# A change to a kernel

A Trainium2 kernel in Tile for eight cores. Each change is traced through the code before it is run; then its result is given, and at the end why.

## The inputs

From the reference program:

~~~python
kernel_name = 'mk_xattn_ffn_d1_seqx_r8_83caf0'
~~~

The reference program's inputs, by name, type and shape, before any split over the cores:

~~~text
x: bfloat16 [32, 64, 512]
ctx_4096: bfloat16 [32, 64, 512]
L0_xattn_Wq: bfloat16 [512, 64]
L0_xattn_Wk: bfloat16 [512, 64]
L0_xattn_Wv: bfloat16 [512, 64]
L0_xattn_Wo: bfloat16 [64, 512]
L0_xattn_bo: bfloat16 [64]
L0_xattn_g: bfloat16 [1, 64, 1]
L0_ffn_U_top: bfloat16 [512, 64]
L0_ffn_S_top: bfloat16 [64]
L0_ffn_Vh_top: bfloat16 [64, 512]
L0_ffn_U_tail: bfloat16 [512, 448]
L0_ffn_S_tail: bfloat16 [448]
L0_ffn_Vh_tail: bfloat16 [448, 512]
L0_ffn_U_tail_r: bfloat16 [512, 4]
L0_ffn_S_tail_r: bfloat16 [4]
L0_ffn_Vh_tail_r: bfloat16 [4, 512]
L0_ffn_alpha: bfloat16 [64]
L0_ffn_beta: bfloat16 [64]
L0_ffn_D: bfloat16 [4]
L0_ffn_R: bfloat16 [4, 4]
L0_ffn_bias: bfloat16 [512]
~~~

## The kernel

This version passes the check below.

~~~python
import concourse.bass as bass
import concourse.tile as tile
from concourse import mybir
from concourse.libnrt import PhysicalAddress
from concourse.replica_groups import get_dma_mask_from_physical, logical_to_physical_core_id
BF = mybir.dt.bfloat16
F32 = mybir.dt.float32
AF = mybir.ActivationFunctionType
ALU = mybir.AluOpType
AX = mybir.AxisListType
ET = mybir.EngineType
ALL = ("core_a", "core_b", "hbm")
def input_shard_spec():
    return {
        "x": (ALL, None, None),
        "ctx_4096": (ALL, None, None),
        "L0_ffn_U_top": (ALL, None),
        "L0_ffn_U_tail": (ALL, None),
        "L0_ffn_U_tail_r": (ALL, None),
    }
def kernel(tc: tile.TileContext, ins: dict, outs: list) -> None:
    nc = tc.nc
    out = outs[0]
    I = {k.replace("L0_xattn_", "").replace("L0_ffn_", ""): v for k, v in ins.items()}
    with (
        nc.allow_low_precision("bf16 intermediates"),
        nc.allow_non_contiguous_dma("small parameter vectors"),
        tc.tile_pool(name="per", bufs=1) as per,
        tc.tile_pool(name="wk", bufs=2) as wkp,
        tc.tile_pool(name="lg", bufs=2, space=bass.MemoryType.PSUM) as lgp,
        tc.tile_pool(name="acc", bufs=2, space=bass.MemoryType.PSUM) as accp,
        tc.tile_pool(name="atp", bufs=1, space=bass.MemoryType.PSUM) as atp,
        tc.tile_pool(name="smp", bufs=1, space=bass.MemoryType.PSUM) as smp,
        tc.manual_schedule(),
    ):
        def T(name, shape, dt=BF):
            return per.tile(shape, dt, name=name)
        def acc(dt=F32, n=512):
            return accp.tile([128, n], dt, name="acc" if dt == F32 else "accb", tag="acc")
        V_, S_, G_, A_, P_ = nc.vector, nc.sync, nc.gpsimd, nc.scalar, nc.tensor
        ctx = [T(f"ctx{P}", [128, 512]) for P in range(2)]
        xin = [T(f"xin{P}", [128, 512]) for P in range(2)]
        wk, wq, wv = (T(n, [128, 4, 64]) for n in ("wk", "wq", "wv"))
        wo = T("wo", [64, 512])
        V = T("V", [128, 4, 512])
        U = T("U", [64, 512])
        Vr = T("Vr", [4, 512])
        Rm = T("Rm", [4, 4])
        sS = T("sS", [128, 4])
        sab = T("sab", [64, 2])
        sr = T("sr", [4, 2])
        g_bc = T("g_bc", [128, 64])
        bo_r = T("bo_r", [1, 64])
        bias_bc = T("bias_bc", [128, 512])
        def pair(t, P):
            return t[2 * P:2 * P + 2, :, :].rearrange("b c n -> (b c) n")
        def rows(w):
            return w[:, :].rearrange("(j p) c -> p j c", p=128)
        ident = T("ident", [128, 128])
        sel2 = T("sel2", [128, 2])
        ones = T("ones", [128, 1])
        one_r = T("one_r", [1, 128])
        c512 = T("c512", [128, 128])
        mhalf = T("mhalf", [128, 8], F32)
        wobd = T("wobd", [128, 4, 2, 64])
        Gbd = T("Gbd", [128, 8, 128])
        warm = T("warm", [128, 512])
        UrT = T("UrT", [4, 64])
        sums = smp.tile([128, 512], F32, name="sums")
        V_.memset(warm[:], 0.0)
        V_.memset(ones[:], 1.0)
        V_.memset(one_r[:], 1.0)
        V_.memset(sel2[:], 0.0)
        V_.memset(sel2[0:64, 0:1], 1.0)
        V_.memset(sel2[64:128, 1:2], 1.0)
        V_.memset(mhalf[:], -0.5)
        V_.memset(c512[:], 1.0 / 512)
        V_.memset(wobd[:], 0.0)
        V_.memset(Gbd[:], 0.0)
        G_.memset(ident[:], 0.0)
        G_.affine_select(out=ident[:], in_=ident[:], compare_op=ALU.not_equal, fill=1.0, base=0, pattern=[[-1, 128]], channel_multiplier=1)
        S_.dma_start(out=wk[:], in_=rows(I["Wk"]))
        A_.dma_start(out=ctx[0][:], in_=pair(I["ctx_4096"], 0))
        S_.dma_start(out=xin[0][:], in_=pair(I["x"], 0))
        A_.dma_start(out=wq[:], in_=rows(I["Wq"]))
        S_.dma_start(out=xin[1][:], in_=pair(I["x"], 1))
        A_.dma_start(out=wo[:], in_=I["Wo"][:, :])
        S_.dma_start(out=wv[:], in_=rows(I["Wv"]))
        A_.dma_start(out=ctx[1][:], in_=pair(I["ctx_4096"], 1))
        G_.dma_start(out=sS[0:64, 0:1], in_=I["S_top"][:].unsqueeze(1))
        G_.dma_start(out=sab[:, 0:1], in_=I["alpha"][:].unsqueeze(1))
        G_.dma_start(out=sab[:, 1:2], in_=I["beta"][:].unsqueeze(1))
        G_.dma_start(out=sS[64:128, 0:1], in_=I["S_tail"][0:64].unsqueeze(1))
        G_.dma_start(out=sS[:, 1:4], in_=I["S_tail"][64:448].rearrange("(j p) -> p j", p=128))
        S_.dma_start(out=U[:, 0:64], in_=I["U_top"][:, :])
        S_.dma_start(out=U[:, 64:512], in_=I["U_tail"][:, :])
        S_.dma_start(out=V[:, 1:4, :], in_=I["Vh_tail"][64:448, :].rearrange("(j p) n -> p j n", p=128))
        S_.dma_start(out=V[0:64, 0, :], in_=I["Vh_top"][:, :])
        S_.dma_start(out=V[64:128, 0, :], in_=I["Vh_tail"][0:64, :])
        S_.dma_start(out=sr[:, 0:1], in_=I["S_tail_r"][:].unsqueeze(1))
        S_.dma_start(out=sr[:, 1:2], in_=I["D"][:].unsqueeze(1))
        S_.dma_start(out=Rm[:], in_=I["R"][:, :])
        S_.dma_start(out=UrT[:], in_=I["U_tail_r"][:, :].rearrange("o r -> r o"))
        S_.dma_start(out=Vr[:], in_=I["Vh_tail_r"][:, :])
        S_.dma_start(out=bo_r[:], in_=I["bo"][:].unsqueeze(0))
        S_.dma_start(out=g_bc[:], in_=I["g"][0, :, 0].partition_broadcast(128))
        S_.dma_start(out=bias_bc[:], in_=I["bias"][:].partition_broadcast(128))
        xn = [T(f"xn{P}", [128, 512]) for P in range(2)]
        xc = [T(f"xc{P}", [128, 512]) for P in range(2)]
        xb = [T(f"xb{P}", [128, 512]) for P in range(2)]
        mv = T("mv", [128, 2, 2], F32)
        vpe = T("vpe", [128, 2], F32)
        rstd1 = T("rstd1", [128, 2], F32)
        def ln1_stats(P):
            st = wkp.tile([128, 6], F32, name="st")
            V_.bn_stats(out=st[:], in_=xin[P][:])
            V_.bn_aggr(out=mv[:, P, :], in_=st[:])
            V_.tensor_scalar(vpe[:, P:P + 1], mv[:, P, 1:2], 1e-5, None, op0=ALU.add)
            G_.tensor_tensor(rstd1[:, P:P + 1], vpe[:, P:P + 1], mhalf[:, 0:1], op=ALU.pow)
        def ln1_apply(P):
            V_.tensor_scalar(xn[P][:], xin[P][:], mv[:, P, 0:1], rstd1[:, P:P + 1], op0=ALU.subtract, op1=ALU.mult)
        def x_side(P):
            G_.tensor_scalar(xc[P][:], xin[P][:], mv[:, P, 0:1], None, op0=ALU.subtract)
            G_.tensor_tensor(xb[P][:], xin[P][:], bias_bc[:], op=ALU.add)
        def transpose_dup(w, name):
            ps = acc(BF)
            for j in range(4):
                for d in range(2):
                    P_.transpose(ps[64 * d:64 * d + 64, j * 128:(j + 1) * 128], w[:, j, :], ident[:])
            t = T(name, [128, 512])
            V_.tensor_copy(t[:], ps[:])
            return t
        def transpose4(src, name):
            ps = acc(BF)
            for c in range(4):
                P_.transpose(ps[:, c * 128:(c + 1) * 128], src[:, c * 128:(c + 1) * 128], ident[:])
            t = T(name, [128, 512])
            V_.tensor_copy(t[:], ps[:])
            return t
        lgt = {}
        et = {}
        def logits(tile_id):
            kind, P, i = tile_id
            ps = lgp.tile([128, 2, 512], F32, name="lg", tag="lg")
            for b in range(2):
                r = slice(64 * b, 64 * b + 64)
                if kind == "k":
                    P_.matmul(ps[:, b, :], lhsT=ctx[P][r, i * 128:(i + 1) * 128], rhs=wkT[r, :], start=True, stop=True)
                else:
                    P_.matmul(ps[:, b, :], lhsT=wqT[r, i * 128:(i + 1) * 128], rhs=xn[P][r, :], start=True, stop=True)
            lgt[tile_id] = ps
        def expo(tile_id):
            kind, P, i = tile_id
            t = T(f"e{kind}{P}{i}", [128, 2, 512])
            A_.activation(t[:], lgt[tile_id][:], AF.Exp)
            et[tile_id] = t
        aps = [None, None]
        AT = [None, None]
        MT = [None, None]
        kinv = T("kinv", [128, 2, 8], F32)
        Rall = T("Rall", [128, 2, 4, 16])
        pn = [[None] * 4 for _ in range(2)]
        def k_acc(P, c):
            if c == 0:
                aps[P] = atp.tile([128, 512], F32, name="aps")
            for b in range(2):
                P_.matmul(aps[P][64 * b:64 * b + 64, :], lhsT=ctxT[P][:, c * 128 + 64 * b:c * 128 + 64 * b + 64], rhs=et["k", P, c][:, b, :], start=(c == 0), stop=(c == 3))
        def k_evict(P):
            t = T(f"AT{P}", [128, 512])
            V_.tensor_copy(t[:], aps[P][:])
            AT[P] = t
        def k_sum(P):
            sps = sums[:, 128 + 8 * P:136 + 8 * P]
            for j in range(4):
                for b in range(2):
                    for c in range(4):
                        P_.matmul(sps[:, j * 2 + b:j * 2 + b + 1], lhsT=et["k", P, c][:, b, j * 128:(j + 1) * 128], rhs=ones[:], start=(c == 0), stop=(c == 3))
            V_.reciprocal(kinv[:, P, :], sps[:, 0:8])
        def make_MT(P):
            mps = acc()
            for h in range(8):
                pr = slice(64 * (h % 2), 64 * (h % 2) + 64)
                P_.matmul(mps[pr, (h // 2) * 128:(h // 2) * 128 + 128], lhsT=AT[P][:, h * 64:(h + 1) * 64], rhs=Gbd[:, h, :], start=True, stop=True)
            t = T(f"MT{P}", [128, 4, 2, 64])
            V_.tensor_tensor(t[:].rearrange("p j b o -> p (j b) o"), mps[:].rearrange("p (k o) -> p k o", o=64), kinv[:, P, :].unsqueeze(2).broadcast_to([128, 8, 64]), op=ALU.mult)
            MT[P] = t
        def q_sum(P, j):
            sps = sums[:, (P * 4 + j) * 16:(P * 4 + j) * 16 + 16]
            for b in range(2):
                for c in range(4):
                    k = (b * 4 + c) * 2
                    P_.matmul(sps[:, k:k + 2], lhsT=et["q", P, j][:, b, c * 128:(c + 1) * 128], rhs=sel2[:], start=True, stop=True)
            V_.reciprocal(Rall[:, P, j, :], sps[:, 0:16])
        def q_norm(P, j):
            bps = accp.tile([128, 2, 512], BF, name="bps", tag="acc")
            for b in range(2):
                for c in range(4):
                    for hp in range(2):
                        k = (b * 4 + c) * 2 + hp
                        P_.transpose(bps[64 * hp:64 * hp + 64, b, c * 128:(c + 1) * 128], Rall[:, P, j, k:k + 1].broadcast_to([128, 64]), ident[:])
            t = T(f"p{P}{j}", [128, 2, 512])
            V_.tensor_tensor(t[:], et["q", P, j][:], bps[:], op=ALU.mult)
            pn[P][j] = t
        fps_ = [None, None]
        def final(P, js):
            if fps_[P] is None:
                fps_[P] = acc()
                P_.matmul(fps_[P][:], lhsT=one_r[:], rhs=bo_r[:].unsqueeze(1).broadcast_to([1, 8, 64]), start=True, stop=False, skip_group_check=True)
            for j in js:
                for c in range(4):
                    for b in range(2):
                        k = c * 128 + b * 64
                        P_.matmul(fps_[P][:, k:k + 64], lhsT=pn[P][j][:, b, c * 128:(c + 1) * 128], rhs=MT[P][:, j, b, :], start=False, stop=(j == 3 and c == 3 and b == 1), skip_group_check=True)
        def k3(t):
            return t.rearrange("p (k o) -> p k o", o=64)
        x2_, at_, sq2_ = [None, None], [None, None], [None, None]
        def tail_a(P, act_sqrt):
            fps = fps_[P]
            sq = wkp.tile([128, 512], BF, name="sq")
            A_.activation(sq[:], fps[:], AF.Square)
            og = wkp.tile([128, 512], BF, name="og")
            V_.tensor_tensor(k3(og[:]), k3(fps[:]), g_bc[:].unsqueeze(1).broadcast_to([128, 8, 64]), op=ALU.mult)
            ss = wkp.tile([128, 8], F32, name="ss")
            V_.tensor_reduce(ss[:], k3(sq[:]), axis=AX.X, op=ALU.add)
            V_.tensor_scalar(ss[:], ss[:], 1e-24, 1.0 / 64, op0=ALU.max, op1=ALU.mult)
            rn = wkp.tile([128, 8], F32, name="rn")
            if act_sqrt:
                sr_ = wkp.tile([128, 8], F32, name="srt")
                A_.activation(sr_[:], ss[:], AF.Sqrt)
                V_.reciprocal(rn[:], sr_[:])
            else:
                G_.tensor_tensor(rn[:], ss[:], mhalf[:], op=ALU.pow)
            at = wkp.tile([128, 512], BF, name="at")
            V_.tensor_tensor(k3(at[:]), k3(og[:]), rn[:].unsqueeze(2).broadcast_to([128, 8, 64]), op=ALU.mult)
            x2 = wkp.tile([128, 512], BF, name="x2")
            V_.tensor_tensor(x2[:], at[:], xT[P][:], op=ALU.add)
            x2_[P], at_[P] = x2, at
        def tail_sq2(P):
            sq2 = wkp.tile([128, 512], BF, name="sq2")
            A_.activation(sq2[:], x2_[P][:], AF.Square)
            sq2_[P] = sq2
        def tail_b(P, act_sqrt):
            x2, at, sq2 = x2_[P], at_[P], sq2_[P]
            zps = acc()
            abps = acc(BF)
            sps = sums[:, 144 + 2 * P:146 + 2 * P]
            for c in range(4):
                cs = slice(c * 128, (c + 1) * 128)
                P_.matmul(zps[:], lhsT=x2[:, cs], rhs=wall[:, :, c * 64:(c + 1) * 64], start=(c == 0), stop=(c == 3))
            for src, k in ((x2, 0), (sq2, 1)):
                for c in range(4):
                    cs = slice(c * 128, (c + 1) * 128)
                    P_.matmul(sps[:, k:k + 1], lhsT=src[:, cs], rhs=ones[:], start=(c == 0), stop=(c == 3))
            for c in range(4):
                cs = slice(c * 128, (c + 1) * 128)
                P_.transpose(abps[:, cs], at[:, cs], ident[:])
            ms = wkp.tile([128, 2], F32, name="ms")
            V_.tensor_scalar(ms[:], sps[:, 0:2], 1.0 / 512, None, op0=ALU.mult)
            nv = wkp.tile([128, 1], F32, name="nv")
            V_.scalar_tensor_tensor(nv[:], ms[:, 0:1], ms[:, 0:1], ms[:, 1:2], op0=ALU.mult, op1=ALU.subtract)
            rs = wkp.tile([128, 1], F32, name="rs")
            vv = wkp.tile([128, 1], F32, name="vv")
            if act_sqrt:
                V_.tensor_scalar(nv[:], nv[:], 0.0, -1e-5, op0=ALU.min, op1=ALU.add)
                A_.activation(vv[:], nv[:], AF.Sqrt, scale=-1.0)
                V_.reciprocal(rs[:], vv[:])
            else:
                V_.tensor_scalar(vv[:], nv[:], -1.0, 0.0, op0=ALU.mult, op1=ALU.max)
                V_.tensor_scalar(vv[:], vv[:], 1e-5, None, op0=ALU.add)
                G_.tensor_tensor(rs[:], vv[:], mhalf[:, 0:1], op=ALU.pow)
            xa = wkp.tile([128, 512], BF, name="xa")
            V_.tensor_tensor(xa[:], abps[:], xb[P][:], op=ALU.add)
            V_.scalar_tensor_tensor(y[P][:], zps[:], rs[:], xa[:], op0=ALU.mult, op1=ALU.add)
        def make_G1():
            wops = acc(BF)
            for j in range(4):
                P_.transpose(wops[:, j * 64:(j + 1) * 64], wo[:, j * 128:(j + 1) * 128], ident[0:64, 0:64])
            for h in range(2):
                pr = slice(64 * h, 64 * h + 64)
                V_.tensor_scalar(wobd[pr, :, h, :], wops[pr, 0:256].rearrange("p (j o) -> p j o", o=64), 0.125, None, op0=ALU.mult)
        def make_G2():
            gps = acc()
            for j in range(4):
                for d in range(2):
                    P_.matmul(gps[64 * d:64 * d + 64, j * 128:(j + 1) * 128], lhsT=wv[:, j, :], rhs=wobd[:, j, :, :].rearrange("p a o -> p (a o)"), start=True, stop=True)
            Gs = T("Gs", [128, 8, 64])
            V_.tensor_copy(Gs[:], gps[:].rearrange("p (h o) -> p h o", o=64))
            for b in range(2):
                pr = slice(64 * b, 64 * b + 64)
                G_.tensor_copy(Gbd[pr, :, 64 * b:64 * b + 64], Gs[pr, :, :])
        W = {}
        def weff_s():
            s1 = T("s1", [128, 4], F32)
            G_.tensor_copy(s1[:], sS[:])
            tmp = T("tmp", [64, 1], F32)
            G_.tensor_tensor(tmp[:], sS[0:64, 0:1], sab[:, 0:1], op=ALU.mult)
            G_.tensor_tensor(tmp[:], tmp[:], sab[:, 1:2], op=ALU.add)
            G_.tensor_scalar(s1[0:64, 0:1], tmp[:], 0.0, None, op0=ALU.max)
            W["s1"] = s1
        def weff_s2():
            BdT = T("BdT", [4, 64])
            srr = T("srr", [4, 1], F32)
            G_.tensor_scalar(srr[:], sr[:, 1:2], 0.0, None, op0=ALU.max)
            G_.tensor_tensor(srr[:], srr[:], sr[:, 0:1], op=ALU.mult)
            G_.tensor_scalar(BdT[:], UrT[:], srr[:], None, op0=ALU.mult)
            W["BdT"] = BdT
        def weff_1():
            s1 = W["s1"]
            ups = acc(BF)
            for j in range(4):
                P_.transpose(ups[:, j * 64:(j + 1) * 64], U[:, j * 128:(j + 1) * 128], ident[0:64, 0:64])
            UT = T("UT", [128, 4, 64])
            V_.tensor_tensor(UT[:], ups[:, 0:256].rearrange("p (j o) -> p j o", o=64), s1[:].unsqueeze(2).broadcast_to([128, 4, 64]), op=ALU.mult)
            W["UT"] = UT
        def weff_2a():
            BdT = W["BdT"]
            P_.matmul(sums[0:4, 256:320], lhsT=Rm[:], rhs=BdT[:], start=True, stop=True)
            BRT = T("BRT", [4, 64])
            V_.tensor_copy(BRT[:], sums[0:4, 256:320])
            W["BRT"] = BRT
        def weff_2():
            UT, BRT = W["UT"], W["BRT"]
            wps = acc()
            for it in range(4):
                for j in (1, 2, 3, 0):
                    P_.matmul(wps[:, it * 64:(it + 1) * 64], lhsT=V[:, j, it * 128:(it + 1) * 128], rhs=UT[:, j, :], start=(j == 1), stop=False)
                P_.matmul(wps[:, it * 64:(it + 1) * 64], lhsT=Vr[:, it * 128:(it + 1) * 128], rhs=BRT[:], start=False, stop=True)
            wsb = T("wsb", [128, 4, 64])
            V_.tensor_copy(wsb[:].rearrange("p a o -> p (a o)"), wps[:, 0:256])
            W["wsb"] = wsb
        def weff_3():
            wsb = W["wsb"]
            cmps = sums[:, 192:256]
            for it in range(4):
                P_.matmul(cmps[:, 0:64], lhsT=c512[:], rhs=wsb[:, it, :], start=(it == 0), stop=(it == 3))
            V_.tensor_tensor(wc[:].rearrange("p (a o) -> p a o", o=64), wsb[:], cmps[:, 0:64].unsqueeze(1).broadcast_to([128, 4, 64]), op=ALU.subtract)
        wc = T("wc", [128, 256])
        wall = T("wall", [128, 8, 256])
        recv = T("recv", [128, 7, 2, 512])
        y = [T(f"y{P}", [128, 512]) for P in range(2)]
        ov = out[:, :, :].rearrange("(r q b) c n -> (b c) r q n", q=2, b=2)
        groups = [list(range(8))]
        with tc.collective(replica_groups=groups, shared_outs=[wall[:], recv[:]], sems=3) as cc:
            def gather_w():
                inc = cc.remote_dma_broadcast_einops(wall[:], wc[:], remote_sem=cc.sems[0], repeat="R p f -> S p R f")
                cc.wait_inc(cc.sems[0], inc, acquire=[wall[:]])
            def send(P):
                for arm in tc.SwitchCoreId([ET.Pool, ET.SP], n=128):
                    rank = arm.logical % 8
                    base = arm.logical - rank
                    tgt = PhysicalAddress.from_phys(logical_to_physical_core_id(base, 0))
                    if rank != 0:
                        mask = get_dma_mask_from_physical(arm.pa.phys, tgt.phys)
                        cc.remote_dma(recv[:, rank - 1, P, :], y[P][:], remote_sem=cc.sems[1 + P], pid=tgt.pnc, routing_id=tgt.rid, dma_engine_mask=mask)
                    else:
                        tot = 0
                        for r in range(1, 8):
                            src = logical_to_physical_core_id(base + r, 0)
                            tot += bin(get_dma_mask_from_physical(src, tgt.phys)).count("1")
                        nc.sync.dma_start(out=ov[:, 0, P, :], in_=y[P][:])
                        cc.wait_inc(cc.sems[1 + P], tot, acquire=[recv[:, :, P, :]])
                        nc.sync.dma_start(out=ov[:, 1:8, P, :], in_=recv[:, :, P, :])
            def setT(lst, P, src, name):
                return lambda: lst.__setitem__(P, transpose4(src[P], name))
            def keep_warm(n, w=512):
                t = lgp.tile([128, 2, 512], F32, name="lg", tag="lg")
                for _ in range(n):
                    P_.matmul(t[:, 0, 0:w], lhsT=warm[:, 0:128], rhs=warm[:, 0:w], start=True, stop=True)
            keep_warm(5)
            wkT = transpose_dup(wk, "wkT")
            keep_warm(4, 256)
            ctxT = [None, None]
            xT = [None, None]
            order = [("k", 0, 0), ("k", 0, 1), ("q", 0, 0), ("k", 0, 2), ("q", 0, 1), ("k", 0, 3), ("q", 0, 2), ("k", 1, 0),
                     ("q", 0, 3), ("k", 1, 1), ("q", 1, 0), ("k", 1, 2), ("q", 1, 1), ("k", 1, 3), ("q", 1, 2), ("q", 1, 3)]
            ln1_stats(0)
            logits(order[0])
            weff_s()
            ctxT[0] = transpose4(ctx[0], "ctxT0")
            logits(order[1])
            wqT = transpose_dup(wq, "wqT")
            ln1_apply(0)
            ex = {
                0: [lambda: ln1_stats(1)],
                1: [setT(ctxT, 1, ctx, "ctxT1"), make_G1, lambda: ln1_apply(1)],
                2: [weff_s2, make_G2, weff_1],
                3: [weff_2a],
                4: [weff_2],
                5: [weff_3, gather_w, lambda: k_evict(0), lambda: x_side(0)],
                6: [lambda: k_sum(0), lambda: make_MT(0), lambda: x_side(1)],
                8: [setT(xT, 0, xc, "xT0")],
                10: [lambda: final(0, [0, 1, 2, 3])],
                11: [lambda: tail_a(0, False)],
                12: [setT(xT, 1, xc, "xT1")],
                13: [lambda: k_evict(1)],
                14: [lambda: k_sum(1), lambda: make_MT(1)],
                15: [lambda: tail_sq2(0), lambda: tail_b(0, False), lambda: send(0)],
            }
            for i, t in enumerate(order):
                expo(t)
                if i + 2 < len(order):
                    logits(order[i + 2])
                if i and order[i - 1][0] == "q":
                    q_norm(*order[i - 1][1:])
                if t[0] == "k":
                    k_acc(*t[1:])
                else:
                    q_sum(*t[1:])
                for f in ex.get(i, []):
                    f()
            dummy = T("dummy", [128, 1], F32)
            A_.activation(dummy[:], ones[:], AF.Sqrt)
            q_norm(1, 3)
            final(1, [0, 1, 2, 3])
            tail_a(1, True)
            keep_warm(8)
            tail_sq2(1)
            tail_b(1, True)
            send(1)
~~~

## The check

Each version is built for the chip and then run in the instruction-level simulator with its race detector on. The run must end, and the outputs must be finite and agree with the reference within bounds. A version can fail by a data race, a semaphore race, a deadlock, NaN or inf, wrong values, a read of memory that it has not written, or a refusal by the build. The simulator fills memory that was never written with NaN and refuses most reads of bytes that still belong to an earlier tile. Tile gives a tile its slot at its first write; tiles of one tag take their slots in the order in which the code first writes them, while other ready work may be reordered; a deadlock over slots is found when the kernel is built.

## Change 1, to the kernel above

~~~diff
--- before.py
+++ after.py
@@ -169,13 +169,13 @@
             t = T(f"AT{P}", [128, 512])
             V_.tensor_copy(t[:], aps[P][:])
             AT[P] = t
-        def k_sum(P):
+        def k_sum(P, c):
             sps = sums[:, 128 + 8 * P:136 + 8 * P]
             for j in range(4):
                 for b in range(2):
-                    for c in range(4):
-                        P_.matmul(sps[:, j * 2 + b:j * 2 + b + 1], lhsT=et["k", P, c][:, b, j * 128:(j + 1) * 128], rhs=ones[:], start=(c == 0), stop=(c == 3))
-            V_.reciprocal(kinv[:, P, :], sps[:, 0:8])
+                    P_.matmul(sps[:, j * 2 + b:j * 2 + b + 1], lhsT=et["k", P, c][:, b, j * 128:(j + 1) * 128], rhs=ones[:], start=False, stop=(c == 3), skip_group_check=True)
+            if c == 3:
+                V_.reciprocal(kinv[:, P, :], sps[:, 0:8])
         def make_MT(P):
             mps = acc()
             for h in range(8):
@@ -189,7 +189,7 @@
             for b in range(2):
                 for c in range(4):
                     k = (b * 4 + c) * 2
-                    P_.matmul(sps[:, k:k + 2], lhsT=et["q", P, j][:, b, c * 128:(c + 1) * 128], rhs=sel2[:], start=True, stop=True)
+                    P_.matmul(sps[:, k:k + 2], lhsT=et["q", P, j][:, b, c * 128:(c + 1) * 128], rhs=sel2[:], start=False, stop=True, skip_group_check=True)
             V_.reciprocal(Rall[:, P, j, :], sps[:, 0:16])
         def q_norm(P, j):
             bps = accp.tile([128, 2, 512], BF, name="bps", tag="acc")
@@ -204,7 +204,7 @@
         fps_ = [None, None]
         def final(P, js):
             if fps_[P] is None:
-                fps_[P] = acc()
+                fps_[P] = acc() if P == 0 else lgp.tile([128, 2, 512], F32, name="lg", tag="lg")[:, 0, :]
                 P_.matmul(fps_[P][:], lhsT=one_r[:], rhs=bo_r[:].unsqueeze(1).broadcast_to([1, 8, 64]), start=True, stop=False, skip_group_check=True)
             for j in js:
                 for c in range(4):
@@ -214,7 +214,8 @@
         def k3(t):
             return t.rearrange("p (k o) -> p k o", o=64)
         x2_, at_, sq2_ = [None, None], [None, None], [None, None]
-        def tail_a(P, act_sqrt):
+        rn_, og_, rs_, xa_, z_, ab_ = {}, {}, {}, {}, {}, {}
+        def t1(P, act_sqrt):
             fps = fps_[P]
             sq = wkp.tile([128, 512], BF, name="sq")
             A_.activation(sq[:], fps[:], AF.Square)
@@ -230,19 +231,22 @@
                 V_.reciprocal(rn[:], sr_[:])
             else:
                 G_.tensor_tensor(rn[:], ss[:], mhalf[:], op=ALU.pow)
+            rn_[P], og_[P] = rn, og
+        def t2(P):
             at = wkp.tile([128, 512], BF, name="at")
-            V_.tensor_tensor(k3(at[:]), k3(og[:]), rn[:].unsqueeze(2).broadcast_to([128, 8, 64]), op=ALU.mult)
+            V_.tensor_tensor(k3(at[:]), k3(og_[P][:]), rn_[P][:].unsqueeze(2).broadcast_to([128, 8, 64]), op=ALU.mult)
             x2 = wkp.tile([128, 512], BF, name="x2")
             V_.tensor_tensor(x2[:], at[:], xT[P][:], op=ALU.add)
-            x2_[P], at_[P] = x2, at
-        def tail_sq2(P):
             sq2 = wkp.tile([128, 512], BF, name="sq2")
-            A_.activation(sq2[:], x2_[P][:], AF.Square)
-            sq2_[P] = sq2
-        def tail_b(P, act_sqrt):
+            x2_[P], at_[P], sq2_[P] = x2, at, sq2
+        def t3(P):
             x2, at, sq2 = x2_[P], at_[P], sq2_[P]
-            zps = acc()
-            abps = acc(BF)
+            A_.activation(sq2[:], x2[:], AF.Square)
+            if P == 0:
+                zps, abps = acc(), acc(BF)
+            else:
+                zps = lgp.tile([128, 2, 512], F32, name="lg", tag="lg")[:, 0, :]
+                abps = acc(BF)
             sps = sums[:, 144 + 2 * P:146 + 2 * P]
             for c in range(4):
                 cs = slice(c * 128, (c + 1) * 128)
@@ -250,27 +254,33 @@
             for src, k in ((x2, 0), (sq2, 1)):
                 for c in range(4):
                     cs = slice(c * 128, (c + 1) * 128)
-                    P_.matmul(sps[:, k:k + 1], lhsT=src[:, cs], rhs=ones[:], start=(c == 0), stop=(c == 3))
+                    P_.matmul(sps[:, k:k + 1], lhsT=src[:, cs], rhs=ones[:], start=False, stop=(c == 3), skip_group_check=True)
             for c in range(4):
                 cs = slice(c * 128, (c + 1) * 128)
                 P_.transpose(abps[:, cs], at[:, cs], ident[:])
+            z_[P], ab_[P] = zps, abps
+        def t4(P, act_sqrt):
+            sps = sums[:, 144 + 2 * P:146 + 2 * P]
             ms = wkp.tile([128, 2], F32, name="ms")
             V_.tensor_scalar(ms[:], sps[:, 0:2], 1.0 / 512, None, op0=ALU.mult)
             nv = wkp.tile([128, 1], F32, name="nv")
             V_.scalar_tensor_tensor(nv[:], ms[:, 0:1], ms[:, 0:1], ms[:, 1:2], op0=ALU.mult, op1=ALU.subtract)
             rs = wkp.tile([128, 1], F32, name="rs")
             vv = wkp.tile([128, 1], F32, name="vv")
+            nw = wkp.tile([128, 1], F32, name="nw")
+            V_.tensor_scalar(nw[:], nv[:], 0.0, -1e-5, op0=ALU.min, op1=ALU.add)
             if act_sqrt:
-                V_.tensor_scalar(nv[:], nv[:], 0.0, -1e-5, op0=ALU.min, op1=ALU.add)
-                A_.activation(vv[:], nv[:], AF.Sqrt, scale=-1.0)
-                V_.reciprocal(rs[:], vv[:])
+                A_.activation(vv[:], nw[:], AF.Sqrt, scale=-1.0)
             else:
-                V_.tensor_scalar(vv[:], nv[:], -1.0, 0.0, op0=ALU.mult, op1=ALU.max)
-                V_.tensor_scalar(vv[:], vv[:], 1e-5, None, op0=ALU.add)
+                G_.tensor_scalar(vv[:], nw[:], -1.0, None, op0=ALU.mult)
                 G_.tensor_tensor(rs[:], vv[:], mhalf[:, 0:1], op=ALU.pow)
             xa = wkp.tile([128, 512], BF, name="xa")
-            V_.tensor_tensor(xa[:], abps[:], xb[P][:], op=ALU.add)
-            V_.scalar_tensor_tensor(y[P][:], zps[:], rs[:], xa[:], op0=ALU.mult, op1=ALU.add)
+            V_.tensor_tensor(xa[:], ab_[P][:], xb[P][:], op=ALU.add)
+            if act_sqrt:
+                V_.reciprocal(rs[:], vv[:])
+            rs_[P], xa_[P] = rs, xa
+        def t5(P):
+            V_.scalar_tensor_tensor(y[P][:], z_[P][:], rs_[P][:], xa_[P][:], op0=ALU.mult, op1=ALU.add)
         def make_G1():
             wops = acc(BF)
             for j in range(4):
@@ -314,7 +324,7 @@
             W["UT"] = UT
         def weff_2a():
             BdT = W["BdT"]
-            P_.matmul(sums[0:4, 256:320], lhsT=Rm[:], rhs=BdT[:], start=True, stop=True)
+            P_.matmul(sums[0:4, 256:320], lhsT=Rm[:], rhs=BdT[:], start=False, stop=True, skip_group_check=True)
             BRT = T("BRT", [4, 64])
             V_.tensor_copy(BRT[:], sums[0:4, 256:320])
             W["BRT"] = BRT
@@ -332,7 +342,7 @@
             wsb = W["wsb"]
             cmps = sums[:, 192:256]
             for it in range(4):
-                P_.matmul(cmps[:, 0:64], lhsT=c512[:], rhs=wsb[:, it, :], start=(it == 0), stop=(it == 3))
+                P_.matmul(cmps[:, 0:64], lhsT=c512[:], rhs=wsb[:, it, :], start=False, stop=(it == 3), skip_group_check=True)
             V_.tensor_tensor(wc[:].rearrange("p (a o) -> p a o", o=64), wsb[:], cmps[:, 0:64].unsqueeze(1).broadcast_to([128, 4, 64]), op=ALU.subtract)
         wc = T("wc", [128, 256])
         wall = T("wall", [128, 8, 256])
@@ -366,54 +376,59 @@
                 t = lgp.tile([128, 2, 512], F32, name="lg", tag="lg")
                 for _ in range(n):
                     P_.matmul(t[:, 0, 0:w], lhsT=warm[:, 0:128], rhs=warm[:, 0:w], start=True, stop=True)
-            keep_warm(5)
+            keep_warm(4)
+            P_.matmul(sums[:, 511:512], lhsT=warm[:, 0:128], rhs=ones[:], start=True, stop=True, skip_group_check=True)
             wkT = transpose_dup(wk, "wkT")
-            keep_warm(4, 256)
+            wqT = transpose_dup(wq, "wqT")
             ctxT = [None, None]
             xT = [None, None]
             order = [("k", 0, 0), ("k", 0, 1), ("q", 0, 0), ("k", 0, 2), ("q", 0, 1), ("k", 0, 3), ("q", 0, 2), ("k", 1, 0),
                      ("q", 0, 3), ("k", 1, 1), ("q", 1, 0), ("k", 1, 2), ("q", 1, 1), ("k", 1, 3), ("q", 1, 2), ("q", 1, 3)]
             ln1_stats(0)
+            keep_warm(2, 256)
             logits(order[0])
             weff_s()
             ctxT[0] = transpose4(ctx[0], "ctxT0")
             logits(order[1])
-            wqT = transpose_dup(wq, "wqT")
             ln1_apply(0)
             ex = {
                 0: [lambda: ln1_stats(1)],
-                1: [setT(ctxT, 1, ctx, "ctxT1"), make_G1, lambda: ln1_apply(1)],
-                2: [weff_s2, make_G2, weff_1],
-                3: [weff_2a],
-                4: [weff_2],
-                5: [weff_3, gather_w, lambda: k_evict(0), lambda: x_side(0)],
-                6: [lambda: k_sum(0), lambda: make_MT(0), lambda: x_side(1)],
-                8: [setT(xT, 0, xc, "xT0")],
-                10: [lambda: final(0, [0, 1, 2, 3])],
-                11: [lambda: tail_a(0, False)],
-                12: [setT(xT, 1, xc, "xT1")],
-                13: [lambda: k_evict(1)],
-                14: [lambda: k_sum(1), lambda: make_MT(1)],
-                15: [lambda: tail_sq2(0), lambda: tail_b(0, False), lambda: send(0)],
+                1: [setT(ctxT, 1, ctx, "ctxT1"), lambda: ln1_apply(1)],
+                2: [make_G1, make_G2, weff_s2],
+                4: [weff_1, weff_2a],
+                6: [weff_2, lambda: k_evict(0)],
+                7: [weff_3, gather_w, lambda: x_side(0), lambda: make_MT(0)],
+                8: [setT(xT, 0, xc, "xT0"), lambda: x_side(1)],
+                10: [lambda: final(0, [0, 1, 2, 3]), lambda: t1(0, False)],
+                12: [setT(xT, 1, xc, "xT1"), lambda: t2(0)],
+                14: [lambda: k_evict(1), lambda: t3(0), lambda: make_MT(1)],
+                15: [lambda: t4(0, False)],
             }
             for i, t in enumerate(order):
                 expo(t)
                 if i + 2 < len(order):
                     logits(order[i + 2])
-                if i and order[i - 1][0] == "q":
-                    q_norm(*order[i - 1][1:])
                 if t[0] == "k":
                     k_acc(*t[1:])
                 else:
                     q_sum(*t[1:])
+                if i and order[i - 1][0] == "q":
+                    q_norm(*order[i - 1][1:])
+                if t[0] == "k":
+                    k_sum(*t[1:])
                 for f in ex.get(i, []):
                     f()
             dummy = T("dummy", [128, 1], F32)
             A_.activation(dummy[:], ones[:], AF.Sqrt)
+            final(1, [0, 1, 2])
             q_norm(1, 3)
-            final(1, [0, 1, 2, 3])
-            tail_a(1, True)
-            keep_warm(8)
-            tail_sq2(1)
-            tail_b(1, True)
+            t5(0)
+            send(0)
+            final(1, [3])
+            t1(1, True)
+            keep_warm(6)
+            t2(1)
+            t3(1)
+            t4(1, True)
+            t5(1)
             send(1)
~~~

### Trace

1. The hunks in order.
- `k_sum(P, c)`: one chunk per call, `start=False`; the reciprocal runs only at c == 3. Bank `sums`, columns 128–143.
- `q_sum`: `start=False`, `sums` columns 0–127.
- `final`: for P=1 the accumulator comes from tag "lg".
- The tail is split into `t1`..`t5`. `t3(0)` takes two "acc" tiles; `t3(1)` takes one "lg" and one "acc". New tile `nw`.
- `weff_2a`, `weff_3`: `start=False`, columns 256–319 and 192–255.
- Driver: a clearing matmul on `sums[:, 511:512]`, `wqT` made earlier, fewer warm matmuls, a new `ex` table, `k_sum` each k trip, a new order after the loop.

2. Does `start=False` ever add to garbage in `sums`? The clearing matmul has lhsT `warm[:, 0:128]`, so M = 128, four quadrants. By the Trainium skill's PSUM page, `first_mm` clears the bits of the whole 2 KiB bank over the quadrants written. The first later write to a column therefore overwrites. Columns: q_sum (P*4+j)*16 gives 0–15 for (0,0), 64–79 for (1,0), 112–127 for (1,3); k_sum 128–135 and 136–143; tail 144–145 and 146–147; cmps 192–255; weff_2a 256–319; clear 511. All are disjoint, and each group is used once. No other `start=True` on this bank remains: q_sum, k_sum, t3, weff_2a and weff_3 are all switched. That matters, since a k_sum group now stays open from trip 0 to trip 5. The clearing matmul is traced before any of them on TensorE, whose matmuls complete in program order. Closed.

3. Are all k_sum chunks issued before the reciprocal is used? k trips are i = 0, 1, 3, 5 for P=0 and 7, 9, 11, 13 for P=1. c == 3 falls at 5 and 13. `make_MT(0)` is at 7, `make_MT(1)` at 14. Closed. VectorE reads of other columns of `sums` beside TensorE writes share a bank, but they are within one tensor, and same-bank accesses by two engines are serialized there.

4. Moved work, names first. `W["BdT"]` is set at 2 and read by `weff_2a` at 4; `W["s1"]` is set before the loop and read at 4; `UT` and `BRT` from 4 are read at 6; `wsb` from 6 at 7; `gather_w` at 7 fills `wall`, read by `t3(0)` at 14. `Gbd` is complete after `make_G2` at 2. `k_evict(0)` at 6 precedes `k_acc(1, 0)` at 7, so the single `aps` slot is free in time. `xc[0]` is written at 7 and transposed at 8; `xc[1]` at 8 and 12. `xb[0]` is ready at 7 for `t4(0)`. `wqT` precedes `logits(("q",0,0))` at i = 0. `pn[0][3]` is made at i = 9, before `final(0)` at 10; `pn[1][2]` at i = 15, before `final(1, [0, 1, 2])`. Closed.

5. Arithmetic of `t4`: `nv` = mean² − E[x²] = −var; `nw` = min(nv, 0) − 1e-5 = −(var + eps). The Sqrt with scale −1 and the GpSimd multiply by −1 both give var + eps. `nw`, `vv` and `rs` are in SBUF, so the GpSimd operands are legal. Values agree.

6. "lg" slots, two of two banks. After the loop: `final(1)` takes the slot of logits (q,1,2), read by `expo` at 14; `keep_warm(6)` takes that of (q,1,3), read at 15; `zps` of `t3(1)` needs the fps slot, or the warm one. The fps readers are in `t1(1)`, before `t3(1)`. Closed. The PSUM total is unchanged: 4 + 2 + 1 + 1 = 8 banks.

7. "acc" slots, two of one bank. At i = 10, `final(0)` takes one, and `t1(0)` in the same trip holds its last readers. At 11 `q_norm(1,0)`, at 12 `setT(xT,1)` and at 13 `q_norm(1,1)` each finish with their own VectorE read. At 14 the list is `k_evict(1)`, `t3(0)`, `make_MT(1)`.
 - `zps, abps = acc(), acc(BF)` in `t3(0)`: both are written by TensorE there, and neither is read there.
 - The only reader of `abps` is `V_.tensor_tensor(xa[:], ab_[P][:], ...)` in `t4(0)`, at trip 15.
 - The only reader of `zps` is `V_.scalar_tensor_tensor(y[P][:], z_[P][:], ...)` in `t5(0)`, after the loop.
 - `make_MT(1)` then executes `mps = acc()` and writes it: a third tile of the tag while both slots are live.

 In the old order `tail_b(0)` wrote and read both tiles within one call, so no third request came between.

8. Can the request at 14 be met? The matmuls into `mps` wait for the release of `zps` or `abps`. Both releases come from VectorE instructions. In code order VectorE next has `make_MT(1)`'s `V_.tensor_tensor(t[:]..., mps[:]...)`, which waits for `mps`; behind it stand the xa add of `t4(0)` and the y write of `t5(0)`. VectorE is a strict FIFO by the Trainium skill's PSUM page. The cycle is: mps matmul → slot release → xa add or y write → MT multiply ahead in the queue → mps matmul. It holds whichever of the two slots is offered.

9. Could reordering break it? The data dependences alone have no cycle: the xa add needs `abps` and `xb[0]`, not `mps`. A scheduler free to hoist `t4(0)` on VectorE ahead of the MT multiply would release `abps`, and `mps`, then bps (1,2), then bps (1,3), could pass through that slot while `zps` holds the other. The body, however, runs under `tc.manual_schedule()`, whose name says that the code order is kept; its definition is not printed. With the written order kept, nothing ahead of the MT multiply frees a slot. The remaining uncertainty is whether ready work may still pass it.

10. Remaining places. After the loop, `q_norm(1, 3)` precedes `t5(0)`, with `zps` alone still held, so one slot cycles; fine by itself. `send(0)` follows `t5(0)`, and its semaphores `cc.sems[1 + P]` are untouched. `at`, `x2`, `sq2`, `rs` and `xa` have two buffers for two values of P. `fps_[1]` and `z_[1]` are slices of a tile, used only with further slicing.

11. Weighing: the sums, values, names and semaphores close. The one fault is three live "acc" tiles on two slots at trip 14, with both releases written behind the consumer of the third. The forecast is a slot deadlock found while the kernel is built; the chance of a pass rests on the scheduler being allowed to move `t4(0)` forward.

Verdict before the run: it deadlocks (chance of passing: 23 in 100).

### Result

The version deadlocked.

~~~text
concourse.bass_interp.DeadlockException: Deadlock detected!
Tile acc_769 (needed by I-770, InstMatmult from kernel.py::183) is waiting for a slot of tag 'acc' (without tag= or offset=, a tile's tag is its name) of pool 'acc' (bufs=2); all of that tag's slots are held by acc_751, accb_752.
If the tiles on a line above must be live at the same time, raise bufs= for their tag or give some of them another tag.
Core 0, ins I-771, InstMatmult from kernel.py::183 deadlocked waiting for instruction I-770, InstMatmult from kernel.py::183 to start in instruction I-771
Core 0, ins I-772, InstMatmult from kernel.py::183 deadlocked waiting for instruction I-770, InstMatmult from kernel.py::183 to start in instruction I-772
Core 0, ins I-774, InstMatmult from kernel.py::183 deadlocked waiting for instruction I-771, InstMatmult from kernels/tile_own_e
~~~

## Trying a fix

Steps 7 and 8 found this fault: acc_769 is mps of make_MT(1), and acc_751 and accb_752 are zps and abps of t3(0). The reader of abps must precede make_MT(1) and also q_norm(1, 2), so t4(0) moves into trip 14, directly after t3(0).

~~~diff
--- before.py
+++ after.py
@@ -402,6 +402,5 @@
                 10: [lambda: final(0, [0, 1, 2, 3]), lambda: t1(0, False)],
                 12: [setT(xT, 1, xc, "xT1"), lambda: t2(0)],
-                14: [lambda: k_evict(1), lambda: t3(0), lambda: make_MT(1)],
-                15: [lambda: t4(0, False)],
+                14: [lambda: k_evict(1), lambda: t3(0), lambda: t4(0, False), lambda: make_MT(1)],
             }
             for i, t in enumerate(order):
~~~

The xa add now stands before the MT multiply on VectorE and frees the slot of abps. While zps holds one slot until t5(0), mps, the bps of q_norm(1, 2) and that of q_norm(1, 3) pass through the other in turn. The inputs of t4(0) are ready: xb[0] from trip 7 and the sums from t3(0). No space is added. The risk left is a hidden fault in the start=False groups or the sliced lg tiles. Chance of passing: 87 in 100.

The patched version passed the check.

The run confirms that the order `t3(0)`, `t4(0)`, `make_MT(1)` passes the check; it was not run on a chip. The patch cures the fault for the check and gives up `t4(0)`'s place in trip 15. The "must precede make_MT(1)" in the first paragraph of the try is too strong: `make_MT(1)` could instead stand before `t3(0)`, with `t4(0)` closing trip 14 ahead of `q_norm(1, 2)`; no run tested that.

## Why change 1 failed

The rule, from the message and the tag's slot count: under the kept code order, a third tile of a two-slot tag cannot be written until the last use of one holder has had its place.

On a chip. The build stops while the instructions are being ordered, so no program exists and nothing reaches a chip.

The trace in hindsight. The forecast was right, and for the real cause. Steps 7 and 8 decided it. Step 11 is false in one point: it calls the request at trip 14 the one fault. In the failing version `q_norm(1, 2)` at trip 15 is traced before that trip's `t4(0)`, so its `bps` would also have asked for an "acc" slot while `zps` and `abps` held both; moving `make_MT(1)` alone would not have been enough. Step 5 is false in its wording, though not in its conclusion: the GpSimd multiply gives var + eps, while the Sqrt activation takes var + eps as its input and gives the square root of it, which `V_.reciprocal(rs[:], vv[:])` then inverts. No run showed that second request by itself; it follows from the code order, and the patched version serves both requests. Step 9 left open whether ready work may pass the MT multiply, because the definition behind `tc.manual_schedule()` is not printed; the result settles that doubt for this case, since `t4(0)` was not moved ahead to free a slot.

To carry over. When a function that writes and reads pool tiles is split into stages under a kept code order, count the live tiles of each tag at every first write of a tile in and between the stages, and check that a holder's last use stands in the code before the first write that would otherwise exceed `bufs`.
